# A change to a kernel

A Trainium2 kernel in raw Bass. Each change is traced through the code before it is run; then its result is given, and at the end why.

## The inputs

From the reference program:

~~~python
kernel_name = 'mk_adaln_ffn_d2_seqx_r4_e2e80c'
~~~

The reference program's inputs, by name, type and shape:

~~~text
x: float32 [32, 64, 1024]
cond_512: float32 [32, 128]
L0_cond_weights: float32 [4, 64, 64, 3]
L0_cond_biases: float32 [4, 64]
L0_cond_mod_w: float32 [4, 64, 128]
L0_cond_mod_b: float32 [4, 64]
L0_ffn_A: float32 [64, 16, 1024]
L0_ffn_B: float32 [64, 1024, 16]
L0_ffn_Wr: float32 [64, 1024]
L1_cond_weights: float32 [4, 64, 64, 3]
L1_cond_biases: float32 [4, 64]
L1_cond_mod_w: float32 [4, 64, 128]
L1_cond_mod_b: float32 [4, 64]
L1_ffn_qweight: int32 [128, 1024]
L1_ffn_scales: float32 [1024, 1]
L1_ffn_zeros: float32 [1024, 1]
L1_ffn_bias: float32 [1024]
~~~

## The kernel

This version passes the check below. Parts that the changes do not touch are left out, as marked.

~~~python
from contextlib import ExitStack
import numpy as np
import concourse.bass as bass
import concourse.mybir as mybir
F32 = mybir.dt.float32
F32R = mybir.dt.float32r
I32 = mybir.dt.int32
ALU = mybir.AluOpType
ACT = mybir.ActivationFunctionType
AX = mybir.AxisListType
class Buffers:
    pass
B, C, D = 32, 64, 1024
STYLE = 128
P = 128
NPAIR = B // 2
H = D // 2
DOWN_PAIRS, R_PAIRS, E_PAIRS = 3, 4, 4
NE, RANK = 64, 16
KR = NE * RANK
GROUPS = ((0, 384), (384, 768), (768, NE + KR))
ONES, QCOLS = 2, 342
KT = D // P
TAPS = 3
LAYERS = 4
SCALE = 1.0 / float(np.sqrt(C * TAPS ** 2))
# ... lines 27 to 32 left out
def program(nc, t):
    with ExitStack() as outer:
        def sem(name):
            return outer.enter_context(nc.semaphore(name))
        def tensor(stack, name, shape, dt):
            return stack.enter_context(nc.sbuf_tensor(name, shape, dt))
        conv_ps = [outer.enter_context(nc.psum_tensor(f"conv_ps{i}", [P, 512], F32)) for i in range(2)]
        fold_ps = [outer.enter_context(nc.psum_tensor(f"fold_ps{i}", [P, 512], F32)) for i in range(2)]
        prod_ps = [outer.enter_context(nc.psum_tensor(f"prod_ps{i}", [P, 512], F32)) for i in range(2)]
# ... lines 42 to 44 left out
        w1_hi, w1_lo = tensor(outer, "w1_hi", [P, 2, P], F32R), tensor(outer, "w1_lo", [P, 2, P], F32R)
        fold3_hi, fold3_lo = tensor(outer, "fold3_hi", [P, 2, P], F32R), tensor(outer, "fold3_lo", [P, 2, P], F32R)
        fold2_hi, fold2_lo = tensor(outer, "fold2_hi", [P, 6 * C], F32R), tensor(outer, "fold2_lo", [P, 6 * C], F32R)
        down_T = tensor(outer, "down_T", [P, DOWN_PAIRS, C], F32)
        style_tab = tensor(outer, "style_tab", [P, LAYERS, B], F32)
        demod_tab = tensor(outer, "demod_tab", [P, LAYERS, B], F32)
        scale1, bias1, scale2, scale3, bias4 = [tensor(outer, n, [P, B], F32) for n in ("scale1", "bias1", "scale2", "scale3", "bias4")]
        cond_edge = tensor(outer, "cond_edge", [P, 2, B], F32)
        x_in = [tensor(outer, f"x_in{a}", [P, H + 1], F32) for a in range(2)]
        x_scratch = nc.dram_tensor("x_after_first", [NPAIR, P, D], F32, kind="Internal").ap()
        S = Buffers()
        S.link = sem("link")
        S.edges_clear = sem("edges_clear")
        S.edges_loaded = sem("edges_loaded")
        S.edges_copied = sem("edges_copied")
        S.ident_ready = sem("ident_ready")
        S.eps_ready = sem("eps_ready")
        S.pool_link = sem("pool_link")
        S.style_loaded, S.taps_loaded, S.cols_loaded = sem("style_loaded"), sem("taps_loaded"), sem("cols_loaded")
        S.w1_loaded, S.f3_loaded, S.w2_loaded = sem("w1_loaded"), sem("f3_loaded"), sem("w2_loaded")
        S.down_loaded, S.up_loaded, S.turn_loaded = sem("down_loaded"), sem("up_loaded"), sem("turn_loaded")
        S.down_blurred, S.up_blurred, S.turn_blurred = sem("down_blurred"), sem("up_blurred"), sem("turn_blurred")
        S.hi = {g: sem(f"hi_{g}") for g in ("w1", "f3", "f2", "turn", "w2", "down")}
        S.lo = {g: sem(f"lo_{g}") for g in ("w1", "f3", "f2", "turn", "w2", "down")}
        S.down_ready = sem("down_ready")
        S.scale3_ready = sem("scale3_ready")
        S.a_hi_ready, S.a_lo_ready = sem("a_hi_ready"), sem("a_lo_ready")
        S.style_done = sem("style_done")
        S.style_sq_ready = sem("style_sq_ready")
# ... lines 74 to 79 stand in the diff
        S.tables_ready = sem("tables_ready")
        S.inner_done = sem("inner_done")
        S.inner_ready = sem("inner_ready")
        S.root_ready = sem("root_ready")
        S.bias4_ready = sem("bias4_ready")
        S.edge_ready = sem("edge_ready")
        S.edge_done = sem("edge_done")
        S.edges_done = sem("edges_done")
        S.fold3_done = sem("fold3_done")
        S.fold_in_hi = sem("fold_in_hi")
        S.fold_in_ready = sem("fold_in_ready")
        S.fold3_ready = sem("fold3_ready")
        S.fold2_done = sem("fold2_done")
        S.fold3_hi = sem("fold3_hi")
        S.fold2_ready = sem("fold2_ready")
        S.fold2_lo = sem("fold2_lo")
        S.cond_done = sem("cond_done")
        S.cond_out = sem("cond_out")
        S.fold2_hi = sem("fold2_hi")
        S.xin_loaded0 = sem("xin_loaded0")
        S.xin_loaded1 = sem("xin_loaded1")
        S.layer1_done = sem("layer1_done")
        S.xin_hi = sem("xin_hi")
        S.xin_split = sem("xin_split")
        S.cond_ready = sem("cond_ready")
        S.layer1_scaled = sem("layer1_scaled")
        S.layer1_hi = sem("layer1_hi")
        S.layer1_ready = sem("layer1_ready")
        S.turned = sem("turned")
        S.xt_hi = sem("xt_hi")
        S.xt_ready = sem("xt_ready")
        S.x1_ready = sem("x1_ready")
        S.hidden_done = sem("hidden_done")
        S.gated = sem("gated")
        S.gated_turned = sem("gated_turned")
        S.hgt_ready = sem("hgt_ready")
        S.out_done = sem("out_done")
        S.top_max = sem("top_max")
        S.exp_ready = sem("exp_ready")
        S.hgt_hi = sem("hgt_hi")
        S.tail = sem("tail")
        S.res_loaded = sem("res_loaded")
        S.slot_loaded = [sem(f"slot_loaded{k}") for k in range(SLOTS)]
        S.rowsum_read = sem("rowsum_read")
        S.zeros_added = sem("zeros_added")
        S.biased = sem("biased")
        S.y_ready = sem("y_ready")
        S.x1_stored = sem("x1_stored")
        S.quant_loaded = sem("quant_loaded")
        S.consts_loaded = sem("consts_loaded")
        S.ident_clear = sem("ident_clear")
        S.ones_ready = sem("ones_ready")
        S.y_stored = sem("y_stored")
        S.last_stored = sem("last_stored")
        S.quant_ready = sem("quant_ready")
        S.nibble_ready = sem("nibble_ready")
        S.b_hi_ready = sem("b_hi_ready")
        S.b_lo_ready = sem("b_lo_ready")
        S.a_loaded = [sem(f"a_loaded{k}") for k in range(KT)]
        S.b_loaded = [sem(f"b_loaded{k}") for k in range(KT)]
        x_pairs, out_pairs = t["x"], t["out"]
        def low(out, whole, hi):
            return nc.vector.tensor_tensor(out, whole, hi.bitcast(F32), ALU.subtract)
        link_count = [0]
        def link(v, ins):
            link_count[0] += 1
            ins.then_inc(S.link, 1)
            v.wait_ge(S.link, link_count[0])
# ... lines 148 to 158 left out
        def setup_inputs(stack, L, s):
            T = lambda n, s: tensor(stack, f"L{L}_{n}", s, F32)
# ... lines 161 to 166 left out
        def setup_kept(stack, L, s):
            T = lambda n, s: tensor(stack, f"L{L}_{n}", s, F32)
# ... lines 169 to 172 left out
        def setup_down(stack, L, s):
            T = lambda n, s: tensor(stack, f"L{L}_{n}", s, F32)
            s.down_three = T("down_three", [P, 4, C])
            s.down_raw, s.down_sum = T("down_raw", [P, 4, C]), T("down_sum", [P, 2, C])
        def setup_up(stack, L, s):
            T = lambda n, s: tensor(stack, f"L{L}_{n}", s, F32)
            s.up_sum, s.up = T("up_sum", [P, 2, C]), T("up", [P, 6, C])
            s.style_sq = T("style_sq", [P, LAYERS, B])
            s.var, s.root, s.newton = T("var", [P, LAYERS * B]), T("root", [P, LAYERS * B]), T("newton", [P, LAYERS * B])
        def setup_turn(stack, L, s):
            T = lambda n, s: tensor(stack, f"L{L}_{n}", s, F32)
            if not L:
                s.three = T("three", [P, P])
            s.turn_raw, s.turn_out, s.turn_in = T("turn_raw", [P, 11, C]), T("turn_out", [P, 8, C]), T("turn_in", [P, 8, C])
# ... lines 187 to 196 stand in the diff
                s.edge[i], s.edge_hi[i], s.edge_lo[i] = T(f"side{i}", [P, 2, n, B]), T(f"side_hi{i}", [P, 2, n, B], F32R), T(f"side_lo{i}", [P, 2, n, B], F32R)
                s.edge[i + 2], s.edge_hi[i + 2], s.edge_lo[i + 2] = s.edge[i], s.edge_hi[i], s.edge_lo[i]
            s.scaled = T("side_scaled", [P, 2, 3, B])
        mod_b = lambda s, l: s.cols[:, l:l + 1]
        bias_of = lambda s, l: s.cols[:, LAYERS + l:LAYERS + l + 1]
        def first_loads(sp, L, s):
            sp.dma_start(s.head[:, :], t[f"L{L}_head"]).then_inc(S.style_loaded, 16)
            sp.dma_start(s.taps[:, :, :, :], t[f"L{L}_taps"]).then_inc(S.taps_loaded, 16)
            sp.dma_start(s.w1_raw[:, :], t[f"L{L}_w1"]).then_inc(S.w1_loaded, 16)
        def edge_weight_loads(sp, L, s):
            sp.dma_start(s.turn_raw[:, 3:8, :], t[f"L{L}_turn"]).then_inc(S.turn_loaded, 16)
            sp.dma_start(s.w2_raw[:, :], t[f"L{L}_w2"]).then_inc(S.w2_loaded, 16)
        def edge_loads(sp, s, samples):
            src = x_scratch.rearrange("p (two c) (f j) -> c (p two) f j", two=2, f=2)[:, samples, :, :]
# ... lines 211 to 216 left out
        def edge_copies(v, s, bufs):
            v.wait_ge(S.x1_ready, 2 * NPAIR + 1)
            v.wait_ge(S.edges_clear, 1)
            for two in range(2):
                n = B - 2 + two
                rows = bufs.res[two * C:(two + 1) * C, :].rearrange("c (f j) -> c f j", f=2)
# ... lines 223 to 229 left out
        def style_tensor(pe, L, s):
            pe.wait_ge(S.style_loaded, 16 * (L + 1))
# ... lines 232 to 234 left out
        def squares_tensor(pe, L, s):
            pe.wait_ge(S.style_sq_ready, L + 1)
# ... lines 237 to 239 left out
            last.then_inc(S.squares_done, 1)
        def inner_tensor(pe, L, s, step):
# ... lines 242 to 267 stand in the diff
            nc.scalar.activation(down_T[:, :, :], s.down[:, 1:4, :], ACT.Identity).then_inc(S.down_ready, 1)
        def act_root(act, L, s):
            act.wait_ge(S.squares_done, L + 1)
            if L == 0:
# ... lines 272 to 278 stand in the diff
                pe.wait_ge(S.ident_ready, 1)
                pe.wait_ge(S.three_ready, 1)
                steps = [(s.three, s.down_raw[:, 0:2, :], 0), (s.three, s.down_raw[:, 2:4, :], 1), (ident, s.down_raw[:, 1:2, :], 0),
# ... lines 282 to 291 stand in the diff
                n = blocks.shape[1]
# ... lines 293 to 311 stand in the diff
            for n, two in enumerate((slice(0, 4, 3), slice(2, 0, -1))):
# ... lines 313 to 327 stand in the diff
        pool_links = [0]
        def pool_link(pool, ins):
# ... lines 330 to 368 left out
        def sums_vector(v, L, s):
# ... lines 370 to 375 left out
            end = LAYERS + 2 if L else LAYERS
# ... lines 377 to 416 left out
        def inner_vector(v, L, s, step):
            V = nc.vector
            v.wait_ge(S.inner_done, 2 * L + step + 1)
            if step == 0:
                link(v, V.tensor_tensor(s.inner[:, :], inner_ps[L][:, 0:B], scale3[:, :], ALU.mult))
                V.scalar_tensor_tensor(out=s.inner[:, :], in0=s.inner[:, :], scalar=SCALE, in1=s.bias3[:, :], op0=ALU.mult, op1=ALU.add).then_inc(S.inner_ready, 1)
            else:
                link(v, V.scalar_tensor_tensor(out=bias4[:, :], in0=inner_ps[L][:, B:2 * B], scalar=SCALE, in1=demod_tab[:, 3, :], op0=ALU.mult, op1=ALU.mult))
                V.tensor_scalar(bias4[:, :], bias4[:, :], bias_of(s, 3), None, ALU.add).then_inc(S.bias4_ready, 1)
        def edge_tensor(pe, L, s, layer):
            flat = lambda ap: ap.rearrange("p s j b -> p s (j b)")
# ... lines 428 to 434 stand in the diff
                for m in range(2):
                    last = products(sides(prod_ps[m], 2), (2 * m, 2 * m + 1), tiles(s.turn_hi), tiles(s.turn_lo), part(s.edge_hi, 1, 2), part(s.edge_lo, 1, 2))
            elif layer == 2:
                last = products(sides(prod_ps[0], 3), (0, 1), tiles(s.w2_hi), tiles(s.w2_lo), part(s.edge_hi, 2, 3), part(s.edge_lo, 2, 3))
            else:
                for side in range(2):
                    one = lambda w: (lambda i: w[3][:, side, i, :])
                    last = products(prod_ps[1][:, side * B:(side + 1) * B], (2 + side, 1 + side, side), windows(s.down_hi), windows(s.down_lo), one(s.edge_hi), one(s.edge_lo))
            last.then_inc(S.edge_done, 1)
        def edge_vector(v, L, s, step):
            V = nc.vector
            lo_half, hi_half = slice(0, C), slice(C, P)
            def wide(tab, like, rows=slice(0, P)):
                return tab[rows, :].unsqueeze(1).broadcast_to([rows.stop - rows.start, like, B])
# ... lines 449 to 519 left out
        def act_fold_start(act, c, bufs, first=False):
            if first:
                act.wait_ge(S.scale3_ready, bufs.first_sample // B + 1)
                act.wait_ge(S.down_ready, bufs.first_sample // B + 1)
            if not first or bufs.first_sample:
                act.wait_ge(S.fold3_done, c)
                act.nop(nofuse=True)
            for a in range(2):
                nc.scalar.activation(bufs.v_hi[:, :, a, :], down_T[:, :, :], ACT.Identity, scale=at(scale3, c, a, bufs)).then_inc(S.fold_in_hi, 1)
# ... lines 529 to 533 left out
        def pe_fold3(pe, c, bufs, first=False):
# ... lines 535 to 548 left out
        def act_fold3(act, c, bufs, first=False):
# ... lines 550 to 563 left out
        def pe_fold2(pe, c, bufs, first=False):
            pe.wait_ge(S.fold3_ready, 2 * c + 2)
            if first:
                pe.wait_ge(S.lo["f2"], bufs.first_sample // B + 1)
            if not first or bufs.first_sample:
                pe.wait_ge(S.fold2_hi, 2 * c)
                pe.wait_ge(S.fold2_ready, c)
            for n, (tile, m, block) in enumerate(FOLD2):
                out = fold_ps[1][:, block * P:(block + 2) * P]
                for i, (w, r) in enumerate(((fold2_hi, bufs.r_hi), (fold2_hi, bufs.r_lo), (fold2_lo, bufs.r_hi))):
                    last = nc.tensor.matmul(out, windows(w)(tile), r[:, m:R_PAIRS:2, :, :], start=(n == 0 and i == 0),
                                            stop=(n == len(FOLD2) - 1 and i == 2), skip_group_check=True)
            last.then_inc(S.fold2_done, 1)
        def act_fold2(act, c, bufs, first=False):
# ... lines 578 to 596 left out
        def act_split(act, c, a, bufs, first=False):
# ... lines 598 to 604 left out
        def dve_split(v, c, a, bufs, first=False):
# ... lines 606 to 613 left out
        def pe_layer1(pe, c, a, bufs, first=False):
# ... lines 615 to 621 left out
        def act_layer1(act, c, a, bufs):
            act.wait_ge(S.layer1_done, 2 * c + a + 1)
            act.nop(nofuse=True)
            ps, hi = conv_ps[a], bufs.h_hi[a]
            nc.scalar.activation(ps[:, :], ps[:, :], ACT.Identity, bias=at(bias1, c, a, bufs), scale=at(scale1, c, a, bufs)).then_inc(S.layer1_scaled, 1)
            act.wait_ge(S.layer1_scaled, 2 * c + a + 1)
            nc.scalar.activation(hi[0:C, 1:H + 1], ps[0:C, :], ACT.Identity)
            nc.scalar.activation(hi[C:P, 2:H + 2], ps[C:P, :], ACT.Identity).then_inc(S.layer1_hi, 1)
# ... lines 630 to 640 left out
        def act_cond(act, c, a, bufs):
            act.wait_ge(S.cond_done, 2 * c + a + 1)
            act.nop(nofuse=True)
            nc.scalar.activation(bufs.cond[:, a, 1:H - 1], conv_ps[a][:, 1:H - 1], ACT.Identity, bias=at(bias4, c, a, bufs),
                                 scale=at(demod_tab[:, LAYERS - 1, :], c, a, bufs)).then_inc(S.cond_out, 1)
# ... lines 646 to 658 left out
        def pe_turn(pe, f, bufs, packed):
            for a in range(2):
                pe.wait_ge(S.cond_ready, 2 * f + a + 1)
                for j in range(4):
                    cols = slice(j, H, 4) if packed else slice(j * P, (j + 1) * P)
                    last = nc.tensor.transpose(turn_ps[a][:, j * P:(j + 1) * P], bufs.cond[:, a, cols], ident[:, :])
                last.then_inc(S.turned, 1)
        def act_turn(act, f, bufs):
            for a in range(2):
                act.wait_ge(S.turned, 2 * f + a + 1)
                nc.scalar.activation(bufs.xt_hi[:, :, a * C:(a + 1) * C], turn_ps[a][:, :].rearrange("p (k o) -> p k o", k=KT),
                                     ACT.Identity).then_inc(S.xt_hi, 1)
        def dve_turn(v, f, bufs):
            for a in range(2):
                v.wait_ge(S.xt_hi, 2 * f + a + 1)
# ... lines 674 to 690 stand in the diff
            for k in range(KT):
                if n == 0:
                    pe.wait_ge(S.a_lo_ready, k + 1)
                last = nc.tensor.matmul(out, bufs.xt_hi[:, k, :], bufs.a_lo[:, k, cols], start=False, stop=(k == KT - 1))
            last.then_inc(S.hidden_done, 1)
        def pe_hidden(pe, f, n, bufs):
# ... lines 697 to 699 left out
            cols = slice(*GROUPS[n])
# ... lines 701 to 712 left out
        def pe_adapter_out_hi(pe, f, bufs, n):
            pe.wait_ge(S.hgt_ready, 2 * f + 2)
            cols = slice(n * 512, (n + 1) * 512)
# ... lines 716 to 720 left out
        def pe_adapter_out_lo(pe, f, bufs, n):
            cols = slice(n * 512, (n + 1) * 512)
# ... lines 723 to 727 left out
        def pe_adapter_out(pe, f, bufs, n):
            pe.wait_ge(S.hgt_ready, 2 * f + 2)
            cols = slice(n * 512, (n + 1) * 512)
# ... lines 731 to 786 left out
        def pe_quant(pe, f, n, bufs, apart=False):
# ... lines 788 to 797 left out
        def dve_second_residual(v, f, bufs, apart=False, last=False):
# ... lines 799 to 821 left out
        set0, set1 = Buffers(), Buffers()
        conv = Buffers()
        conv_buffers(conv)
        level0 = ExitStack()
        buf0 = level_buffers(conv, 0)
        T0 = lambda n, s, d=F32: tensor(level0, n, s, d)
        buf0.a_hi = T0("a_hi", [P, KT, NE + KR], F32R)
        with ExitStack() as stage:
            a_raw = tensor(stage, "a_raw", [P, KT, NE + KR], F32)
        buf0.a_lo = T0("a_lo", [P, KT, NE + KR], F32R)
        buf0.scores, buf0.rest, buf0.rest2 = T0("scores", [P, NE]), T0("rest", [P, NE]), T0("rest2", [P, NE])
        buf0.chosen = buf0.rest
        buf0.gate_exp, buf0.gate, buf0.top = T0("gate_exp", [P, NE]), T0("gate", [P, NE]), T0("top", [P, 2 * 8])
        buf0.neg_max, buf0.norm = T0("neg_max", [P, 1]), T0("norm", [P, 3])
        buf0.cond = T0("cond0", [P, 2, H])
# ... lines 837 to 840 left out
        buf0.b_hi = T0("b_hi", [P, KT, D], F32R)
# ... lines 842 to 848 left out
        buf0.b_lo = T0("b_lo", [P, KT, D], F32R)
        buf0.xt, buf0.res = T0("xt0", [P, KT, 2, P], F32R), T0("res0", [P, D])
        buf0.xt_hi, buf0.xt_lo = buf0.xt[:, :, 0, :], buf0.xt[:, :, 1, :]
        setup_inputs(level0, 1, set1)
        setup_kept(level0, 1, set1)
        buf0.gated = buf0.cond[:, :, :].rearrange("p a h -> p (a h)")
# ... lines 855 to 879 left out
        def act_a(act, first, end):
            act_chunks(act, first, end, S.a_loaded, a_raw, buf0.a_hi, S.a_hi_ready)
        def act_b(act, first, end):
            act_chunks(act, first, end, S.b_loaded, b_raw, buf0.b_hi, S.b_hi_ready)
        def dve_a(v, first, end):
            for k in range(first, end):
                v.wait_ge(S.a_hi_ready, k + 1)
                low(buf0.a_lo[:, k, :], a_raw[:, k, :], buf0.a_hi[:, k, :]).then_inc(S.a_lo_ready, 1)
        def dve_b(v, first, end):
            for k in range(first, end):
                v.wait_ge(S.b_hi_ready, k + 1)
                low(buf0.b_lo[:, k, :], b_raw[:, k, :], buf0.b_hi[:, k, :]).then_inc(S.b_lo_ready, 1)
        def dve_nibbles(v, first, end):
            for k in range(first, end):
                if k >= 2:
                    v.wait_ge(S.quant_ready, k - 1)
                nc.vector.tensor_scalar(nibble[k % 2][:, :], packed[:, :], 4 * k, 15, ALU.logical_shift_right, ALU.bitwise_and).then_inc(S.nibble_ready, 1)
        def act_nibbles(act, first, end):
# ... lines 898 to 930 stand in the diff
            first_loads(sp, 1, set1)
            sp.dma_start(set1.f3_raw[:, :], t["L1_f3"]).then_inc(S.f3_loaded, 16)
            sp.dma_start(set1.cols[:, :], t["L1_cols"]).then_inc(S.cols_loaded, 16)
            with sp.Fori(1, NPAIR - 1) as i:
                sp.wait_ge(S.xin_split, 2 * i + 2)
                sp_load(sp, i + 1, True)
            sp.wait_ge(S.xin_split, 2 * NPAIR)
# ... lines 938 to 940 left out
            sp.dma_start(set1.down_raw[:, :, :], t["L1_down"]).then_inc(S.down_loaded, 16)
            sp.dma_start(set1.up[:, 1:5, :], t["L1_up"]).then_inc(S.up_loaded, 16)
# ... lines 943 to 960 left out
            for n in range(3):
                cols = slice(max(n * QCOLS, ONES) - ONES, (n + 1) * QCOLS - ONES)
                sp.wait_ge(S.y_ready, NPAIR + n)
                sp.dma_start(out_pairs[NPAIR - 1][:, cols], buf1[(END - 1) % SLOTS].res[:, cols]).then_inc(S.last_stored, 16)
            sp.wait_ge(S.last_stored, 48)
        @block.gpsimd
        def _(pool):
# ... lines 968 to 970 left out
            nc.gpsimd.affine_select(out=ident[:, :], in_=ident[:, :], compare_op=ALU.not_equal, fill=1.0, base=0,
                                    pattern=[[-1, P]], channel_multiplier=1).then_inc(S.ident_ready, 1)
# ... lines 973 to 982 stand in the diff
                pool.dma_start(x_scratch[i], buf0.res[:, :]).then_inc(S.x1_stored, 16)
                pool.wait_ge(S.x1_stored, 16 * i + 16)
                pool.dma_start(buf0.res[:, :], x_pairs[i + 1]).then_inc(S.res_loaded, 16)
# ... lines 986 to 1031 left out
            pool.wait_ge(S.y_stored, 16 * (NPAIR - 1))
        @block.tensor
        def _(pe):
# ... lines 1035 to 1067 stand in the diff
                    pe_turn(pe, i, buf0, False)
                    pe_layer1(pe, c, 1, conv)
                    pe_fold3(pe, c, conv, second)
                    pe_hidden(pe, i, 0, buf0)
                    pe_fold2(pe, c, conv, second)
# ... lines 1073 to 1181 left out
        def _(act):
            def edge_tiles(L, s):
                act.wait_ge(S.turn_blurred, L + 1)
                tile_hi(L, s, "turn")
                act.wait_ge(S.w2_loaded, 16 * (L + 1))
                tile_hi(L, s, "w2")
                tile_hi(L, s, "down")
            def ready(L):
                act.wait_ge(S.bias4_ready, L + 1)
                act.wait_ge(S.edges_done, L + 1)
            def split(c, bufs, first=False):
                for a in range(2):
                    act_split(act, c, a, bufs, first)
# ... lines 1195 to 1239 stand in the diff
                    act_fold2(act, c, conv)
                    act_exp(act, i, buf0)
                    act_b(act, 4, KT)
                else:
                    act_turn(act, i, buf0)
                    act_layer1(act, c, 0, conv)
# ... lines 1246 to 1266 left out
            tile_hi(1, set1, "w1")
            act.wait_ge(S.f3_loaded, 32)
            tile_hi(1, set1, "f3")
# ... lines 1270 to 1277 left out
            tile_hi(1, set1, "f2")
# ... lines 1279 to 1354 left out
        def _(v):
            v.sem_inc(S.x1_ready, 1)
            v.sem_inc(S.rowsum_read, 1)
            for a in range(2):
                nc.vector.memset(x_in[a][0:C, H:H + 1], 0.0)
                pads = nc.vector.memset(x_in[a][C:P, 0:1], 0.0)
            pads.then_inc(S.pads_ready, 1)
            def split(c, bufs, first=False):
# ... lines 1363 to 1405 stand in the diff
                    dve_layer1(v, c, 0, conv)
                    dve_fold3(v, c, conv)
# ... lines 1408 to 1533 left out
    head = np.concatenate([cond.T] + [twice(mod_w[l].T) for l in range(LAYERS)], axis=1)
    cols = np.concatenate([twice(mod_b).T, twice(biases).T], axis=1)
# ... lines 1536 to 1538 left out
    same = lambda l: flat(halves(lambda j: by_in(l, [1 + 2 * q - f - j for q in range(2) for f in range(2)])))
# ... lines 1540 to 1552 left out
    sides = lambda first, last: np.stack([np.concatenate(first, axis=2), np.concatenate(last, axis=2)], axis=1).transpose(2, 1, 0, 3)
    out["x_edge"] = np.concatenate([sides([even[:, :, 0:4]], [even[:, :, H - 3:H], pad]),
                                    sides([pad, odd[:, :, 0:3]], [odd[:, :, H - 4:H]])], axis=0)
    for L in range(2):
        g = [a[f"L{L}_cond_{n}"] for n in ("weights", "biases", "mod_w", "mod_b")]
        out.update({f"L{L}_{n}": v for n, v in level_arrays(a["cond_512"], *g).items()})
    rows = lambda m: m.reshape(m.shape[0], KT // 2, P, 2).transpose(2, 1, 3, 0).reshape(P, KT, m.shape[0])
# ... lines 1560 to 1580 left out
~~~

## The check

Each version is built for the chip and then run in the instruction-level simulator with its race detector on. The run must end, and the outputs must be finite and agree with the reference within bounds. A version can fail by a data race, a semaphore race, a deadlock, NaN or inf, wrong values, a read of memory that it has not written, or a refusal by the build. The simulator fills memory that was never written with NaN and refuses most reads of bytes that still belong to an earlier tile.

## Change 1, to the kernel above

~~~diff
--- before.py
+++ after.py
@@ -74,6 +74,8 @@
         S.style_tab_ready = sem("style_tab_ready")
         S.pads_ready = sem("pads_ready")
         S.tiles_cleared = sem("tiles_cleared")
+        S.sides_cleared = sem("sides_cleared")
+        S.down_wide = sem("down_wide")
         S.three_ready = sem("three_ready")
         S.head_blurred = {g: sem(f"head_blurred_{g}") for g in ("down", "f2", "turn")}
         S.squares_done = sem("squares_done")
@@ -187,10 +189,14 @@
         def setup_edges(stack, L, s):
             T = lambda n, s, d=F32: tensor(stack, f"L{L}_{n}", s, d)
             s.w2_raw, s.turn = T("w2_raw", [P, 2 * P]), T("turn", [P, 8, C])
+            s.x_edge = T("x_edge", [P, 2, B, 4])
+            if not L:
+                s.edge = [T("side0", [P, 2, 4, B]), T("side1", [P, 2, 3, B]), T("side2", [P, 2, 4, B])]
+                s.scaled, s.turned = T("side_scaled", [P, 2, 3, B]), T("side_turned", [P, 2, 2, 2, B])
+                return
             s.w2_hi, s.w2_lo = T("w2_hi", [P, 2, P], F32R), T("w2_lo", [P, 2, P], F32R)
             s.turn_hi, s.turn_lo = T("turn_hi", [P, 4, P], F32R), T("turn_lo", [P, 4, P], F32R)
             s.down_hi, s.down_lo = T("down_hi", [P, 5 * C], F32R), T("down_lo", [P, 5 * C], F32R)
-            s.x_edge = T("x_edge", [P, 2, B, 4])
             s.edge, s.edge_hi, s.edge_lo = [None] * 4, [None] * 4, [None] * 4
             for i in range(2):
                 n = 4 - i
@@ -242,26 +248,32 @@
             pe.wait_ge(S.inner_ready, 2 * L + step + 1)
             nc.tensor.matmul(inner_ps[L][:, step * B:(step + 1) * B], s.wsum_T[:, LAYERS + step].rearrange("i two o -> i (two o)"),
                              (s.bias2, s.inner)[step][0:C, :], start=True, stop=True).then_inc(S.inner_done, 1)
+        FOLD_GROUPS = ("w1", "f3", "f2")
         TURN_TILES = ((4, 7), (0, 3), (6, 5), (2, 1))
         flat2 = lambda w: w[:, :, :].rearrange("p q m -> p (q m)")
         def tile_group(s, group):
-            return {"w1": (flat2(w1_hi), flat2(w1_lo), s.w1_raw[:, :]),
-                    "f3": (flat2(fold3_hi), flat2(fold3_lo), s.f3_raw[:, :]),
-                    "w2": (flat2(s.w2_hi), flat2(s.w2_lo), s.w2_raw[:, :]),
-                    "f2": (fold2_hi[:, :], fold2_lo[:, :], flat2(s.up)),
-                    "turn": (flat2(s.turn_hi), flat2(s.turn_lo), flat2(s.turn)),
-                    "down": (s.down_hi[:, :], s.down_lo[:, :], flat2(s.down))}[group]
+            if group == "w1":
+                return flat2(w1_hi), flat2(w1_lo), s.w1_raw[:, :]
+            if group == "f3":
+                return flat2(fold3_hi), flat2(fold3_lo), s.f3_raw[:, :]
+            if group == "f2":
+                return fold2_hi[:, :], fold2_lo[:, :], flat2(s.up)
+            if group == "w2":
+                return flat2(s.w2_hi), flat2(s.w2_lo), s.w2_raw[:, :]
+            if group == "turn":
+                return flat2(s.turn_hi), flat2(s.turn_lo), flat2(s.turn)
+            return s.down_hi[:, :], s.down_lo[:, :], flat2(s.down)
         def tile_hi(L, s, group):
             hi, _, raw = tile_group(s, group)
             scale = SCALE if group in ("w1", "f3", "w2") else 1.0
             nc.scalar.activation(hi, raw, ACT.Identity, scale=scale).then_inc(S.hi[group], 1)
         def raw_lo(v, L, s, group):
             hi, lo, raw = tile_group(s, group)
-            v.wait_ge(S.hi[group], L + 1)
+            v.wait_ge(S.hi[group], L + 1 if group in FOLD_GROUPS else L)
             nc.vector.scalar_tensor_tensor(out=lo, in0=raw, scalar=SCALE, in1=hi.bitcast(F32), op0=ALU.mult, op1=ALU.subtract).then_inc(S.lo[group], 1)
         def blurred_lo(pool, L, s, group):
             hi, lo, blurred = tile_group(s, group)
-            pool.wait_ge(S.hi[group], L + 1)
+            pool.wait_ge(S.hi[group], L + 1 if group in FOLD_GROUPS else L)
             nc.gpsimd.tensor_tensor(lo, blurred, hi.bitcast(F32), ALU.subtract).then_inc(S.lo[group], 1)
         def act_down(act, L, s):
             act.wait_ge(S.down_blurred, L)
@@ -272,7 +284,7 @@
                 act.wait_ge(S.eps_ready, 1)
             nc.scalar.activation(s.root[:, :], tables_ps[L][:, 256:256 + LAYERS * B], ACT.Sqrt, bias=eps_col[:, 0:1],
                                  scale=SCALE * SCALE).then_inc(S.root_ready, 1)
-        head_ps = {"down": fold_ps[1], "f2": prod_ps[1], "turn": prod_ps[1]}
+        head_ps = {"down": fold_ps[1][:, 0:3 * C], "f2": fold_ps[1][:, 3 * C:7 * C], "turn": prod_ps[1]}
         def head_blur(pe, s, group):
             if group == "down":
                 pe.wait_ge(S.down_loaded, 16)
@@ -282,10 +294,10 @@
                          (ident, s.down_raw[:, 0:1, :], 1), (ident, s.down_raw[:, 3:4, :], 1), (ident, s.down_raw[:, 2:3, :], 2)]
             elif group == "f2":
                 pe.wait_ge(S.up_loaded, 16)
+                pe.wait_ge(S.down_ready, 1)
                 steps = [(ident, s.up[:, 1:5, :], 0), (s.three, s.up[:, 1:3, :], 1), (s.three, s.up[:, 3:5, :], 1)]
             else:
                 pe.wait_ge(S.turn_loaded, 16)
-                pe.wait_ge(S.lo["f2"], 1)
                 raw = s.turn_raw[:, 3:8, :]
                 steps = [(ident, raw, 0), (s.three, raw, 1), (s.three, raw, 2), (ident, raw, 3)]
             for i, (w, blocks, first) in enumerate(steps):
@@ -293,19 +305,9 @@
                 last = nc.tensor.matmul(head_ps[group][:, first * C:(first + n) * C], w[:, :], blocks.rearrange("p q c -> p (q c)"),
                                         start=(i == 0), stop=(i == len(steps) - 1), skip_group_check=True)
             last.then_inc(S.head_blurred[group], 1)
-        def head_tile(s, group):
-            return {"f2": (fold2_hi[:, C:5 * C], fold2_lo[:, C:5 * C], head_ps["f2"][:, 0:4 * C], SCALE / 4),
-                    "turn": (flat2(s.turn_hi), flat2(s.turn_lo), flat2(s.turn), 1.0),
-                    "down": (s.down_hi[:, C:4 * C], s.down_lo[:, C:4 * C], flat2(down_T), 1.0)}[group]
-        def head_hi(act, s, group):
-            hi, _, whole, scale = head_tile(s, group)
-            if group == "down":
-                act.wait_ge(S.down_ready, 1)
-            elif group == "turn":
-                act.wait_ge(S.turn_blurred, 1)
-            else:
-                act.wait_ge(S.head_blurred[group], 1)
-            nc.scalar.activation(hi, whole, ACT.Identity, scale=scale).then_inc(S.hi[group], 1)
+        def head_hi(act, s):
+            act.wait_ge(S.head_blurred["f2"], 1)
+            nc.scalar.activation(fold2_hi[:, C:5 * C], head_ps["f2"][:, 0:4 * C], ACT.Identity, scale=SCALE / 4).then_inc(S.hi["f2"], 1)
         def head_turn(act, s):
             act.wait_ge(S.head_blurred["turn"], 1)
             blocks = head_ps["turn"][:, :].rearrange("p (h j c) -> p h j c", h=2, j=4)
@@ -313,15 +315,82 @@
                 last = nc.scalar.activation(s.turn[:, 4 * n:4 * n + 4, :].rearrange("p (h j) c -> p h j c", h=2), blocks[:, ::-1, two, :],
                                             ACT.Identity, scale=SCALE / 4)
             last.then_inc(S.turn_blurred, 1)
-        def head_lo(v, s, group):
-            v.wait_ge(S.hi[group], 1)
+        def head_wide(act, s):
+            act.wait_ge(S.down_ready, 1)
+            nc.scalar.activation(s.down[:, 1:4, :], down_T[:, :, :], ACT.Identity).then_inc(S.down_wide, 1)
+        def head_lo(v, s):
+            v.wait_ge(S.hi["f2"], 1)
             v.wait_ge(S.tiles_cleared, 1)
-            hi, lo, whole, scale = head_tile(s, group)
-            if scale == 1.0:
-                last = low(lo, whole, hi)
+            nc.vector.scalar_tensor_tensor(out=fold2_lo[:, C:5 * C], in0=head_ps["f2"][:, 0:4 * C], scalar=SCALE / 4, in1=fold2_hi[:, C:5 * C].bitcast(F32),
+                                           op0=ALU.mult, op1=ALU.subtract).then_inc(S.lo["f2"], 1)
+        def head_edge_tensor(pe, s, layer):
+            sides = lambda ps, j: ps[:, 0:2 * j * B].rearrange("p (s j) -> p s j", s=2)
+            part = lambda k, i, j: s.edge[k][:, :, i:i + j, :].rearrange("p s j b -> p s (j b)")
+            def sums(out, stationary, moving):
+                n = len(stationary)
+                for i in range(n):
+                    last = nc.tensor.matmul(out, stationary[i], moving[i], start=(i == 0), stop=(i == n - 1))
+                return last
+            pe.wait_ge(S.edge_ready, layer + 1)
+            if layer in (0, 2):
+                if layer:
+                    pe.wait_ge(S.w2_loaded, 16)
+                raw = s.w2_raw if layer else s.w1_raw
+                last = sums(sides(prod_ps[0], 3), [raw[:, i * P:(i + 1) * P] for i in range(2)], [part(layer, i, 3) for i in range(2)])
+            elif layer == 1:
+                pe.wait_ge(S.turn_blurred, 1)
+                w = s.turn[:, :, :].rearrange("p q c -> p (q c)")
+                for m in range(2):
+                    last = sums(sides(prod_ps[m], 2), [w[:, (2 * m + i) * P:(2 * m + i + 1) * P] for i in range(2)], [part(1, i, 2) for i in range(2)])
             else:
-                last = nc.vector.scalar_tensor_tensor(out=lo, in0=whole, scalar=scale, in1=hi.bitcast(F32), op0=ALU.mult, op1=ALU.subtract)
-            last.then_inc(S.lo[group], 1)
+                pe.wait_ge(S.down_wide, 1)
+                w = s.down[:, :, :].rearrange("p q c -> p (q c)")
+                for side in range(2):
+                    last = sums(prod_ps[1][:, side * B:(side + 1) * B], [w[:, q * C:q * C + P] for q in (2 + side, 1 + side, side)],
+                                [s.edge[1][:, side, i, :] for i in range(3)])
+            last.then_inc(S.edge_done, 1)
+        def head_edge_vector(v, s, step):
+            V = nc.vector
+            lo_half, hi_half = slice(0, C), slice(C, P)
+            def wide(tab, like, rows=slice(0, P)):
+                return tab[rows, :].unsqueeze(1).broadcast_to([rows.stop - rows.start, like, B])
+            six = lambda ap: ap[:, :, :, :].rearrange("p s j b -> p (s j) b")
+            blocks = lambda ps, n: ps[:, 0:n * B].rearrange("p (j b) -> p j b", b=B)
+            if step == 0:
+                v.wait_ge(S.edges_loaded, 16)
+                for side in range(2):
+                    last = V.tensor_tensor(s.edge[0][:, side, :, :], s.x_edge[:, side, :, :].rearrange("p b j -> p j b"),
+                                           wide(style_tab[:, 0, :], 4), ALU.mult)
+                last.then_inc(S.edge_ready, 1)
+            if step == 1:
+                v.wait_ge(S.edge_done, 1)
+                v.wait_ge(S.tables_ready, 1)
+                v.wait_ge(S.sides_cleared, 1)
+                link(v, V.scalar_tensor_tensor(out=six(s.scaled), in0=blocks(prod_ps[0], 6), scalar=SCALE, in1=wide(scale1, 6), op0=ALU.mult, op1=ALU.mult))
+                for side, rows, src, dst in ((0, lo_half, slice(0, 3), slice(0, 3)), (0, hi_half, slice(0, 2), slice(1, 3)),
+                                             (1, lo_half, slice(1, 3), slice(0, 2)), (1, hi_half, slice(0, 3), slice(0, 3))):
+                    last = V.tensor_tensor(s.edge[1][rows, side, dst, :], s.scaled[rows, side, src, :], wide(bias1, src.stop - src.start, rows), ALU.add)
+                last.then_inc(S.edge_ready, 1)
+            if step == 2:
+                v.wait_ge(S.edge_done, 2)
+                for m in range(2):
+                    last = V.tensor_tensor(s.turned[:, m, :, :, :].rearrange("p s j b -> p (s j) b"), blocks(prod_ps[m], 4), wide(scale2, 4), ALU.mult)
+                link(v, last)
+                for m, side, rows, src, dst in ((0, 0, lo_half, slice(0, 2), slice(0, 3, 2)), (0, 0, hi_half, slice(0, 1), slice(2, 3)),
+                                                (0, 1, lo_half, slice(1, 2), slice(1, 2)), (0, 1, hi_half, slice(0, 2), slice(1, 4, 2)),
+                                                (1, 0, slice(0, P), slice(0, 2), slice(1, 4, 2)), (1, 1, slice(0, P), slice(0, 2), slice(0, 3, 2))):
+                    last = V.tensor_tensor(s.edge[2][rows, side, dst, :], s.turned[rows, m, side, src, :], wide(s.bias2, len(range(4)[src]), rows), ALU.add)
+                link(v, last)
+                V.tensor_tensor(s.edge[2][lo_half, 0, 0, :], s.edge[2][lo_half, 0, 0, :], s.edge2[lo_half, :], ALU.add)
+                V.tensor_tensor(s.edge[2][hi_half, 1, 3, :], s.edge[2][hi_half, 1, 3, :], s.edge2[hi_half, :], ALU.add).then_inc(S.edge_ready, 1)
+            if step == 3:
+                v.wait_ge(S.edge_done, 3)
+                link(v, V.scalar_tensor_tensor(out=six(s.scaled), in0=blocks(prod_ps[0], 6), scalar=SCALE, in1=wide(scale3, 6), op0=ALU.mult, op1=ALU.mult))
+                V.tensor_tensor(six(s.edge[1]), six(s.scaled), wide(s.bias3, 6), ALU.add).then_inc(S.edge_ready, 1)
+            if step == 4:
+                v.wait_ge(S.edge_done, 4)
+                link(v, V.tensor_tensor(cond_edge[:, :, :], blocks(prod_ps[1], 2), wide(demod_tab[:, 3, :], 2), ALU.mult))
+                V.tensor_scalar(cond_edge[:, :, :], cond_edge[:, :, :], bias_of(s, 3), None, ALU.add).then_inc(S.edges_done, 1)
         def head_down(act, s):
             act.wait_ge(S.head_blurred["down"], 1)
             nc.scalar.activation(flat2(down_T), head_ps["down"][:, 0:DOWN_PAIRS * C], ACT.Identity, scale=SCALE / 8).then_inc(S.down_ready, 1)
@@ -428,7 +497,7 @@
             part = lambda w, k, j: (lambda i: flat(w[k][:, :, i:i + j, :]))
             sides = lambda ps, j: ps[:, 0:2 * j * B].rearrange("p (s j) -> p s j", s=2)
             pe.wait_ge(S.edge_ready, 4 * L + layer + 1)
-            pe.wait_ge(S.lo[("w1", "turn", "w2", "down")[layer]], L + 1)
+            pe.wait_ge(S.lo[("w1", "turn", "w2", "down")[layer]], L + 1 if layer == 0 else L)
             if layer == 0:
                 last = products(sides(prod_ps[0], 3), (0, 1), tiles(w1_hi), tiles(w1_lo), part(s.edge_hi, 0, 3), part(s.edge_lo, 0, 3))
             elif layer == 1:
@@ -674,17 +743,17 @@
                 low(bufs.xt_lo[:, :, a * C:(a + 1) * C], turn_ps[a][:, :].rearrange("p (k o) -> p k o", k=KT),
                     bufs.xt_hi[:, :, a * C:(a + 1) * C]).then_inc(S.xt_ready, 1)
         hidden_ps = (prod_ps[0], prod_ps[1], turn_ps[1])
-        def pe_hidden_hi(pe, f, n, bufs):
-            if n == 0:
+        def pe_hidden_hi(pe, f, chunk, end, bufs):
+            if chunk == 0:
                 pe.wait_ge(S.xt_ready, 2 * f + 2)
                 pe.wait_ge(S.x1_ready, 2 * f + 1)
-            cols = slice(*GROUPS[n])
-            out = hidden_ps[n][:, 0:cols.stop - cols.start]
-            for k in range(KT):
-                if n == 0:
-                    pe.wait_ge(S.a_hi_ready, k + 1)
-                for w in (bufs.xt_hi, bufs.xt_lo):
-                    nc.tensor.matmul(out, w[:, k, :], bufs.a_hi[:, k, cols], start=(k == 0 and w is bufs.xt_hi), stop=False)
+            for k in range(chunk, end):
+                pe.wait_ge(S.a_hi_ready, k + 1)
+                for n in range(3):
+                    cols = slice(*GROUPS[n])
+                    for w in (bufs.xt_hi, bufs.xt_lo):
+                        nc.tensor.matmul(hidden_ps[n][:, 0:cols.stop - cols.start], w[:, k, :], bufs.a_hi[:, k, cols],
+                                         start=(k == 0 and w is bufs.xt_hi), stop=False)
         def pe_hidden_lo(pe, f, n, bufs):
             cols = slice(*GROUPS[n])
             out = hidden_ps[n][:, 0:cols.stop - cols.start]
@@ -898,33 +967,37 @@
             for k in range(first, end):
                 act.wait_ge(S.nibble_ready, k + 1)
                 nc.scalar.activation(quant[:, k, ONES:], nibble[k % 2][:, :], ACT.Identity).then_inc(S.quant_ready, 1)
+        def sp_sample(sp, pair, a):
+            rows = pair[a * C:(a + 1) * C, :]
+            done = (S.xin_loaded0, S.xin_loaded1)[a]
+            sp.dma_start(x_in[a][0:C, 0:H], rows[:, 0:H]).then_inc(done, 16)
+            sp.dma_start(x_in[a][C:P, 1:H + 1], rows[:, H:D]).then_inc(done, 16)
         def sp_load(sp, c, first):
-            src = x_pairs if first else x_scratch
             for a in range(2):
-                rows = src[c if first else c - NPAIR, a * C:(a + 1) * C, :]
-                done = (S.xin_loaded0, S.xin_loaded1)[a]
-                sp.dma_start(x_in[a][0:C, 0:H], rows[:, 0:H]).then_inc(done, 16)
-                sp.dma_start(x_in[a][C:P, 1:H + 1], rows[:, H:D]).then_inc(done, 16)
+                sp_sample(sp, x_pairs[c] if first else x_scratch[c - NPAIR], a)
         block = outer.enter_context(nc.Block())
         @block.sync
         def _(sp):
-            first_loads(sp, 0, set0)
+            sp.dma_start(set0.head[:, :], t["L0_head"]).then_inc(S.style_loaded, 16)
+            sp.dma_start(set0.taps[:, :, :, :], t["L0_taps"]).then_inc(S.taps_loaded, 16)
             sp.dma_start(set0.cols[:, :], t["L0_cols"]).then_inc(S.cols_loaded, 16)
+            sp.dma_start(set0.down_raw[:, :, :], t["L0_down"]).then_inc(S.down_loaded, 16)
+            sp.dma_start(set0.x_edge[:, :, :, :], t["x_edge"]).then_inc(S.edges_loaded, 16)
+            sp.dma_start(set0.w1_raw[:, :], t["L0_w1"]).then_inc(S.w1_loaded, 16)
+            sp_sample(sp, x_pairs[0], 0)
             sp.dma_start(set0.f3_raw[:, :], t["L0_f3"]).then_inc(S.f3_loaded, 16)
-            sp.dma_start(set0.down_raw[:, :, :], t["L0_down"]).then_inc(S.down_loaded, 16)
-            sp_load(sp, 0, True)
             sp.dma_start(set0.up[:, 1:5, :], t["L0_up"]).then_inc(S.up_loaded, 16)
-            sp.dma_start(set0.x_edge[:, :, :, :], t["x_edge"]).then_inc(S.edges_loaded, 16)
+            sp_sample(sp, x_pairs[0], 1)
             edge_weight_loads(sp, 0, set0)
             for k in range(KT):
-                if k == KT // 2:
-                    sp.wait_ge(S.xin_split, 2)
-                    sp_load(sp, 1, True)
                 sp.dma_start(a_raw[:, k, :], t["adapter_in"][:, k, :]).then_inc(S.a_loaded[k], 16)
+            sp.wait_ge(S.xin_split, 2)
+            sp_load(sp, 1, True)
             sp.wait_ge(S.style_done, 1)
-            sp.wait_ge(S.style_sq_ready, 1)
-            sp.wait_ge(S.down_ready, 1)
-            for group in ("w1", "f3", "f2", "turn", "w2", "down"):
+            sp.wait_ge(S.tables_ready, 1)
+            sp.wait_ge(S.turn_blurred, 1)
+            sp.wait_ge(S.edge_done, 1)
+            for group in FOLD_GROUPS:
                 sp.wait_ge(S.lo[group], 1)
             for k in range(KT):
                 sp.dma_start(b_raw[:, k, :], t["adapter_out"][:, k, :]).then_inc(S.b_loaded[k], 16)
@@ -973,10 +1046,9 @@
             pool.wait_ge(S.ident_ready, 1)
             nc.gpsimd.tensor_scalar(set0.three[:, :], ident[:, :], 3.0, None, ALU.mult).then_inc(S.three_ready, 1)
             for w in (fold2_hi, fold2_lo):
-                nc.gpsimd.memset(w[:, :].rearrange("p (q c) -> p q c", c=C)[:, 0:6:5, :].bitcast(F32), 0.0)
-            for w in (set0.down_hi, set0.down_lo):
-                clear = nc.gpsimd.memset(w[:, :].rearrange("p (q c) -> p q c", c=C)[:, 0:5:4, :].bitcast(F32), 0.0)
+                clear = nc.gpsimd.memset(w[:, :].rearrange("p (q c) -> p q c", c=C)[:, 0:6:5, :].bitcast(F32), 0.0)
             clear.then_inc(S.tiles_cleared, 1)
+            pool.wait_ge(S.cond_done, 1)
             pool.dma_start(buf0.res[:, :], x_pairs[0]).then_inc(S.res_loaded, 16)
             def next_residual(i):
                 pool.wait_ge(S.x1_ready, 2 * i + 3)
@@ -1035,33 +1107,32 @@
             style_tensor(pe, 0, set0)
             head_blur(pe, set0, "down")
             squares_tensor(pe, 0, set0)
+            head_blur(pe, set0, "f2")
+            head_blur(pe, set0, "turn")
+            head_edge_tensor(pe, set0, 0)
             pe_layer1(pe, 0, 0, buf0, True)
-            head_blur(pe, set0, "f2")
             pe_fold3(pe, 0, buf0, True)
             pe_layer1(pe, 0, 1, buf0, True)
+            head_edge_tensor(pe, set0, 1)
             pe_fold2(pe, 0, buf0, True)
-            edge_tensor(pe, 0, set0, 0)
             inner_tensor(pe, 0, set0, 0)
-            head_blur(pe, set0, "turn")
             pe_cond(pe, 0, 0, buf0)
             inner_tensor(pe, 0, set0, 1)
-            edge_tensor(pe, 0, set0, 1)
+            head_edge_tensor(pe, set0, 2)
             pe_cond(pe, 0, 1, buf0)
-            edge_tensor(pe, 0, set0, 2)
+            head_edge_tensor(pe, set0, 3)
             pe.wait_ge(S.ident_ready, 1)
             def first_step(i, first, conv=buf0):
                 c = i + 1
                 second = conv is not buf0
                 pe_layer1(pe, c, 0, conv, second)
                 if first:
-                    edge_tensor(pe, 0, set0, 3)
+                    pe_turn(pe, i, buf0, False)
                     pe_layer1(pe, c, 1, conv)
-                    pe_turn(pe, i, buf0, False)
                     pe_fold3(pe, c, conv)
-                    for n in range(3):
-                        pe_hidden_hi(pe, i, n, buf0)
-                        if n == 1:
-                            pe_fold2(pe, c, conv)
+                    pe_hidden_hi(pe, i, 0, 6, buf0)
+                    pe_fold2(pe, c, conv)
+                    pe_hidden_hi(pe, i, 6, KT, buf0)
                     for n in range(3):
                         pe_hidden_lo(pe, i, n, buf0)
                 else:
@@ -1195,45 +1266,44 @@
             nc.scalar.preload_act_table(ACT.Sqrt)
             act.wait_ge(S.w1_loaded, 16)
             tile_hi(0, set0, "w1")
-            act.wait_ge(S.f3_loaded, 16)
-            tile_hi(0, set0, "f3")
             head_down(act, set0)
             act.wait_ge(S.pads_ready, 1)
             act_split(act, 0, 0, buf0, True)
+            act.wait_ge(S.f3_loaded, 16)
+            tile_hi(0, set0, "f3")
             act_root(act, 0, set0)
+            head_hi(act, set0)
             act_split(act, 0, 1, buf0, True)
+            head_turn(act, set0)
+            nc.scalar.preload_act_table(ACT.Exp)
             act_fold_start(act, 0, buf0, True)
-            head_hi(act, set0, "f2")
             act.wait_ge(S.tables_ready, 1)
+            act_layer1(act, 0, 0, buf0)
             act_fold3(act, 0, buf0, True)
-            act_layer1(act, 0, 0, buf0)
+            act.wait_ge(S.sides_cleared, 1)
+            head_wide(act, set0)
+            act_layer1(act, 0, 1, buf0)
+            act_a(act, 0, 1)
             act_fold2(act, 0, buf0, True)
-            head_turn(act, set0)
-            head_hi(act, set0, "turn")
-            act_layer1(act, 0, 1, buf0)
-            act.wait_ge(S.w2_loaded, 16)
-            tile_hi(0, set0, "w2")
-            head_hi(act, set0, "down")
+            act_a(act, 1, 3)
             split(1, buf0)
             act.wait_ge(S.bias4_ready, 1)
             act_cond(act, 0, 0, buf0)
-            act_a(act, 0, 2)
+            act_a(act, 3, 4)
+            act_fold_start(act, 1, buf0)
             act_cond(act, 0, 1, buf0)
-            act_fold_start(act, 1, buf0)
-            nc.scalar.preload_act_table(ACT.Exp)
-            act_a(act, 2, 3)
+            act_a(act, 4, 5)
             def first_step(i, first, conv=buf0):
                 c = i + 1
                 second = conv is not buf0
                 if first:
-                    act_layer1(act, c, 0, conv)
-                    act_a(act, 3, 4)
                     act.wait_ge(S.edges_done, 1)
                     for a in range(2):
                         act_ends(act, 0, a, buf0)
-                    act_a(act, 4, 5)
+                    act_a(act, 5, 6)
                     act_turn(act, i, buf0)
-                    act_a(act, 5, KT)
+                    act_layer1(act, c, 0, conv)
+                    act_a(act, 6, KT)
                     act_fold3(act, c, conv)
                     act_layer1(act, c, 1, conv)
                     act_b(act, 0, 4)
@@ -1363,43 +1433,43 @@
                 for a in range(2):
                     dve_split(v, c, a, bufs, first)
             dve_pads(v, conv)
+            nc.vector.memset(set0.edge[1][C:P, 0, 0, :], 0.0)
+            nc.vector.memset(set0.edge[1][0:C, 1, 2, :], 0.0)
+            nc.vector.memset(set0.edge[2][:, :, :, :], 0.0)
+            nc.vector.memset(set0.down[:, 0:5:4, :], 0.0).then_inc(S.sides_cleared, 1)
             sums_vector(v, 0, set0)
             style_vector(v, 0, set0)
+            head_edge_vector(v, set0, 0)
             raw_lo(v, 0, set0, "w1")
-            raw_lo(v, 0, set0, "f3")
             tap_sums_vector(v, set0)
             dve_split(v, 0, 0, buf0, True)
+            raw_lo(v, 0, set0, "f3")
             tables_vector(v, 0, set0)
             dve_fold_start(v, 0, buf0)
             dve_split(v, 0, 1, buf0, True)
-            head_lo(v, set0, "f2")
-            edge_vector(v, 0, set0, 0)
+            head_lo(v, set0)
+            head_edge_vector(v, set0, 1)
             dve_fold3(v, 0, buf0)
             bias_vector(v, 0, set0)
             dve_layer1(v, 0, 0, buf0)
+            inner_vector(v, 0, set0, 0)
             dve_fold2(v, 0, buf0)
-            edge_vector(v, 0, set0, 1)
-            inner_vector(v, 0, set0, 0)
-            head_lo(v, set0, "turn")
+            head_edge_vector(v, set0, 2)
             dve_layer1(v, 0, 1, buf0)
             inner_vector(v, 0, set0, 1)
-            raw_lo(v, 0, set0, "w2")
-            edge_vector(v, 0, set0, 2)
+            head_edge_vector(v, set0, 3)
             split(1, buf0)
-            head_lo(v, set0, "down")
-            edge_vector(v, 0, set0, 3)
+            head_edge_vector(v, set0, 4)
             dve_fold_start(v, 1, buf0)
             dve_a(v, 0, 1)
-            edge_vector(v, 0, set0, 4)
             def first_step(i, first=False, conv=buf0):
                 c = i + 1
                 if first:
+                    dve_turn(v, i, buf0)
                     dve_layer1(v, c, 0, conv)
-                    dve_a(v, 1, 2)
-                    dve_turn(v, i, buf0)
-                    dve_a(v, 2, 5)
+                    dve_a(v, 1, 4)
                     dve_fold3(v, c, conv)
-                    dve_a(v, 5, KT)
+                    dve_a(v, 4, KT)
                     dve_layer1(v, c, 1, conv)
                 else:
                     dve_turn(v, i, buf0)
~~~

### Trace

1. Hunks in order.
- Semaphores `sides_cleared` and `down_wide` are added.
- `setup_edges`: level 0 gets `x_edge`, plain fp32 `edge[0..2]`, `scaled` and `turned`; its w2, turn and down hi/lo tiles go.
- `tile_group` becomes lazy; `raw_lo`, `blurred_lo` and `edge_tensor` wait for L, not L+1, outside the fold groups.
- `head_ps`: f2 moves from `prod_ps[1]` to `fold_ps[1]` columns 192:448, beside down.
- New `head_wide`, `head_edge_tensor` and `head_edge_vector`.
- `pe_hidden_hi` loops k outside, n inside.
- SP: loads reordered, guards on b loads changed. Pool: two memsets dropped, residual load waits `cond_done`.
- PE, ACT and DVE prologues and the first `first_step` are reordered.

2. Semaphore totals. Level 0 no longer raises hi/lo of turn, w2 or down. At L=1 the first increment gives 1, and the waits ask L = 1. w1 keeps L+1 = 2. `edge_ready` gets one increment in each of steps 0 to 3, total 4; the level 1 wait is `4 * L + layer + 1` = 5 at layer 0. `edge_done` also totals 4. Left-out lines may wait on these too, but nothing printed asks for the old count.

3. Does f2 in `fold_ps[1]` destroy down? Its first matmul has start, which clears the bank's written bits. PE first does `pe.wait_ge(S.down_ready, 1)`, raised by `head_down`'s read of columns 0:192. That orders both the bits and the ACT read of the bank. f2 is 256 wide, 192:448, inside 512. `head_hi` reads it, then `head_lo` after `S.hi["f2"]`; `pe_fold2` waits `lo["f2"]` >= 1 before its own start. No two engines overlap there.

4. `prod_ps[1]`: the turn blur lost `wait lo["f2"]`, but f2 is no longer in that bank. `head_turn` reads it and raises `turn_blurred`; layer 1 on PE waits for that. Layer 1 also rewrites `prod_ps[0]`, read by DVE step 1, whose last instruction raises `edge_ready` to 2, the awaited value. Layer 2 into `prod_ps[0]` waits 3, after step 2 reads both banks. Layer 3 into `prod_ps[1]` waits 4. Where `tables_ps` and `inner_ps` lie is left out.

5. Layer 0 reads `s.w1_raw` on PE with no `w1_loaded` wait. Is the DMA ordered? PE passed `down_ready` in the f2 blur. ACT raises that in `head_down`, after `act.wait_ge(S.w1_loaded, 16)`. The chain is complete. Layer 2 waits `w2_loaded` itself. `x_edge` has `edges_loaded`.

6. Same-engine reads on DVE need a wait; the Trainium skill (VectorE page) says DRAIN does not make them safe. Step 0 reads `style_tab` right after `style_vector`, whose body is left out. It also produces the squares from the styles, so an internal wait on the table is needed there; the exact line is unseen. Step 1 waits `tables_ready` and `sides_cleared`, then links `scaled`. Step 2 links `turned`, links the bias adds, then adds `edge2`. Steps 3 and 4 link between their pairs.

7. Are all edge bytes written? `edge[1]`: side 0 low rows 0:3, high rows 1:3, with high row 0 cleared; side 1 low rows 0:2, low row 2 cleared, high rows 0:3. Complete. `edge[2]` is wholly cleared, then side 0 low gets 0,2 and 1,3; high gets 2 and 1,3, index 0 staying zero. Side 1 low gets 1 and 0,2, index 3 zero; high gets 1,3 and 0,2. Counts through `len(range(4)[src])` are 2,1,1,2,2,2, matching dst. Both SBUF inputs share their row slice, so start quadrants agree.

8. Step 3 overwrites `edge[1]`, which layer 1 reads: it waits `edge_done` 3, past layer 1. `down`: DVE clears blocks 0 and 4, ACT waits `sides_cleared` and fills 1:4, PE waits `down_wide`. Widest window is q=3, 192:320, exactly 5*64. `down_T` already carries SCALE/8 and turn SCALE/4; layers 0 and 2 use raw weights and SCALE is applied in steps 1 and 3. Values agree. All matmul operands are fp32 pairs from SBUF.

9. Lifetime under b loads. SP waits for `tables_ready` (after root and squares, covering the removed style-square wait), `turn_blurred` (turn_raw and `three`), `edge_done` 1 (w1_raw) and lo of w1, f3 and f2 (down_raw too, through f2's `down_ready`). `w2_raw` is read until `edge_done` 3 and `turn` until `edge_done` 2. They sit in `setup_edges` with the edge buffers, which even before lived past SP's waits; their overlay is left out, and the visible ACT write of `b_hi` comes after `edges_done`.

10. Deadlock walk, prologue. ACT: w1, head_down, split 0, f3, root, head_hi, split 1, head_turn, fold_start. PE: style, down, squares, f2, turn, edge 0, none waiting on a later ACT item. DVE: step 0, w1 lo, split 0, f3 lo, tables (root), fold_start (ACT fold_start, which needs `scale3_ready` from tables), split 1, head_lo, step 1 (edge_done 1). PE then layer1, fold3, layer1, edge 1 (edge_ready 2), fold2, inner 0. DVE `inner_vector` 0 waits `inner_done` 1; PE reaches it after fold2's matmuls, which need `fold3_ready` from the earlier `dve_fold3`. No evacuation of fold2 is needed first. Closed.

11. Continue. PE cond 0 waits fold2 output from `dve_fold2`, next on DVE. DVE step 2 needs edge_done 2, done. inner 1 waits inner_ready 2, raised by `inner_vector` step 0. PE edge 2 gets edge_ready 3; step 3 gets edge_done 3; PE cond 1, edge 3 gets edge_ready 4; step 4 follows. Pair 1 samples come from SP after `xin_split` 2; the eight a loads ahead need nothing. ACT fold_start(1) waits `fold3_done` 1 and precedes DVE's. Pool's `cond_done` wait is met by cond 0, and no residual is needed sooner.

12. First step. ACT waits `edges_done` (step 4, before `dve_fold_start`), ends, a chunk 5, turn, layer1 0, chunks 6 and 7, fold3. PE: layer1 0, turn, layer1 1, fold3, hidden 0..5 (a_hi 6 exists), fold2, hidden 6..7. DVE: turn, layer1 0, a 1..3, fold3, a 4..7. ACT chunks: 0; 1,2; 3; 4; 5; 6,7, each once. DVE: 0; 1..3; 4..7. No cycle.

13. `pe_hidden_hi` opens three groups together, in `prod_ps[0]`, `prod_ps[1]` and `turn_ps[1]`: separate banks, so each start clears only its own. `start` is true only for k=0 with xt_hi. Waiting `xt_ready` 2 comes after `dve_turn`, hence after step 4's read of `prod_ps[1]` and after turn reads. The second chunk call continues with start false.

14. Nothing printed fails. The riskiest access is PE's unguarded read of `w1_raw`, closed by `pe.wait_ge(S.down_ready, 1)` behind ACT's `w1_loaded` wait. Residual doubt lies in left-out bank aliases, overlays and the end of `style_vector`. The forecast is a pass.

Verdict before the run: it passes the check (chance of passing: 77 in 100).

### Result

The version passed the check. It also gave the right result on a Trainium2 chip.

## Why change 1 passed

A near version failed with a data race:

~~~text
RaceCondition: Serialization hazard (Pool instruction with Q7 core 4 writing SBUF partitions 64-79 then Pool instruction with Q7 core 0 writing SBUF partitions 64-79): the earlier instruction is Pool instruction #11 and engine Pool is only synchronized with Pool instructions through #8 when the current instruction issues; two Q7 cores both reading, or both writing, the same 16 SBUF partitions at the same time can corrupt data and hang the Pool engine (seen on trn2 hardware). Make the Pool engine wait for the earlier instruction's completion before it issues the current one.
Earlier instruction:
[cut]
~~~

From that version to this one:

~~~diff
--- before.py
+++ after.py
@@ -365,4 +365,5 @@
             if step == 1:
                 v.wait_ge(S.edge_done, 1)
+                v.wait_ge(S.tables_ready, 1)
                 v.wait_ge(S.sides_cleared, 1)
                 link(v, V.scalar_tensor_tensor(out=six(s.scaled), in0=blocks(prod_ps[0], 6), scalar=SCALE, in1=wide(scale1, 6), op0=ALU.mult, op1=ALU.mult))
@@ -1048,8 +1049,4 @@
                 clear = nc.gpsimd.memset(w[:, :].rearrange("p (q c) -> p q c", c=C)[:, 0:6:5, :].bitcast(F32), 0.0)
             clear.then_inc(S.tiles_cleared, 1)
-            nc.gpsimd.memset(set0.edge[1][C:P, 0, 0, :], 0.0)
-            nc.gpsimd.memset(set0.edge[1][0:C, 1, 2, :], 0.0)
-            nc.gpsimd.memset(set0.edge[2][:, :, :, :], 0.0)
-            nc.gpsimd.memset(set0.down[:, 0:5:4, :], 0.0).then_inc(S.sides_cleared, 1)
             pool.wait_ge(S.cond_done, 1)
             pool.dma_start(buf0.res[:, :], x_pairs[0]).then_inc(S.res_loaded, 16)
@@ -1437,4 +1434,8 @@
                     dve_split(v, c, a, bufs, first)
             dve_pads(v, conv)
+            nc.vector.memset(set0.edge[1][C:P, 0, 0, :], 0.0)
+            nc.vector.memset(set0.edge[1][0:C, 1, 2, :], 0.0)
+            nc.vector.memset(set0.edge[2][:, :, :, :], 0.0)
+            nc.vector.memset(set0.down[:, 0:5:4, :], 0.0).then_inc(S.sides_cleared, 1)
             sums_vector(v, 0, set0)
             style_vector(v, 0, set0)
~~~

The easiest place to break was the clearing of the new level 0 tiles. This version does it on VectorE, from `nc.vector.memset(set0.edge[1][C:P, 0, 0, :], 0.0)` to the clear of `set0.down`, which raises `S.sides_cleared`. DVE step 1 and ACT before `head_wide` both wait for that semaphore.

The near version had the same four memsets on Pool, straight after the two full-height `fold2` clears. `C:P` starts at partition 64. The Q7 cores are counted from the operand's start partition, so core 0 writes 64-79 there, while core 4 writes them in a memset starting at partition 0. The message names exactly those cores and partitions: earlier instruction #11, with Pool synchronized only through #8. The wait on `S.ident_ready` synchronizes Pool through the `ident` select, #8; `three` is then #9 and the two `fold2` clears are #10 and #11. The pair is therefore the last `fold2` clear and the `edge[1][C:P, ...]` memset, although the text naming it is cut.

The rule comes from the message: two Q7 cores may not write the same 16 partitions at once, and Pool must wait for the earlier completion. The Trainium skill (GPSIMD Engine Reference) also says that consecutive Pool instructions are no barrier between cores. The two clears left in that loop both start at partition 0, so each core keeps its partitions. The added `v.wait_ge(S.tables_ready, 1)` is not tied to this message; no version differing only in it is shown.

The trace in hindsight. The forecast was right. Steps 7 and 8 come nearest to the deciding place: they show that the clears and the written rows cover `edge[1]`, `edge[2]` and `down`, and that `sides_cleared` precedes the ACT fill. They do not ask which engine may hold a memset starting at partition 64 beside full-height ones, which is where the near version broke. Step 14 named the `w1_raw` read as riskiest instead; its closure holds. Step 6 inferred a wait inside `style_vector`, step 4 left the place of `tables_ps` and `inner_ps` open, and step 9 left the overlay open. The pass shows no fault from these in the simulator run, and the chip run gave the right result; the unseen lines themselves stay unseen.

To carry over. When clears of partial-height tiles are added beside full-height Pool memsets, work out which Q7 core writes each 16-partition group, counting from each operand's start partition. Where the cores differ, look for a Pool wait on the earlier completion, or see whether the clears stand on another engine with their own semaphore.
